# A change to a kernel

A Trainium2 kernel in raw Bass. Each change is traced through the code before it is run; then its result is given, and at the end why.

## The inputs

From the reference program:

~~~python
kernel_name = 'mk_macaron_d2_jaxref_r8_9049d6'
~~~

The reference program's inputs, by name, type and shape:

~~~text
L0_attn_x: float32 [2, 512, 256]
L0_attn_Wq: float32 [128, 256]
L0_attn_Wk: float32 [128, 256]
L0_attn_Wv: float32 [256, 256]
L0_attn_Wo: float32 [256, 256]
L0_ffn_lut: float32 [16]
L0_ffn_gate_idx: int32 [688, 256]
L0_ffn_up_idx: int32 [688, 256]
L0_ffn_down_idx: int32 [256, 688]
L1_attn_in_proj_w: float32 [1344, 256]
L1_attn_conv_w: float32 [768, 4]
L1_attn_conv_b: float32 [768]
L1_attn_dt_bias: float32 [64]
L1_attn_A_log: float32 [64]
L1_attn_D: float32 [64]
L1_attn_norm_weight: float32 [512]
L1_attn_out_proj_w: float32 [256, 512]
L1_ffn_SU_ug: float32 [256]
L1_ffn_SU_dp: float32 [1024]
L1_ffn_Wscale_ug: float32 [2048]
L1_ffn_Wscale_dp: float32 [256]
L1_ffn_W_up: float32 [1024, 256]
L1_ffn_W_gate: float32 [1024, 256]
L1_ffn_W_down: float32 [256, 1024]
~~~

## The kernel

This version passes the check below. Parts that the changes do not touch are left out, as marked.

~~~python
import concourse.bass as bass
from concourse import mybir
from contextlib import ExitStack
import numpy as np
B = 2
S = 512
D = 256
P = 128
T = S // P
KD = D // P
INTER0 = 688
M0 = -(-INTER0 // P)
LAST0 = INTER0 - (M0 - 1) * P
LUT = 16
INTER1 = 1024
M1 = INTER1 // P
HEADS = 128
TOPK = 32
ROUNDS = TOPK // 8
SETS = 2
GR = 16
G32 = 32
DI = 512
NH = 64
HP = DI // NH
CONVC = 768
CT = CONVC // P
DCONV = 4
LEVELS = 7
NCUM = LEVELS + 3
EPS = 1e-5
LOWEST = -3.0e38
DOWN_DVE = 2
LAG = 2
PHASES = [(kind, b) for kind in ("F0", "A", "F0", "F1", "M", "F1") for b in range(B)]
TILES_OF = {"F0": M0, "F1": M1}
def weave(first, second, every):
    out, rest = [], list(second)
    for i, step in enumerate(first):
        out.append(step)
        if rest and (i + 1) % every == 0:
            out += rest.pop(0)
    return out + sum(rest, [])
def schedule():
    def norm(p):
        return [("stats", p), ("xhat", p), ("front", p)]
    def units(p, m0=0, m1=None):
        return [("unit", p, m) for m in range(m0, TILES_OF[PHASES[p][0]] if m1 is None else m1)]
    def end(p):
        return [("tail", p), ("resid", p)]
    pool_lookups = [("lookpool", i, q) for i in range(DOWN_DVE, M0 // 2) for q in range(4)]
    out = norm(0) + [("look", 0)] + norm(1) + pool_lookups + [("butterfly",), ("look", 1), ("foldug", 0)]
    for m in range(M0):
        out += units(0, m, m + 1)
        out += [("look", m + 2)] if m + 2 < M0 else [("lookdown", m + 2 - M0)]
        out += [("foldug", m + 1)] + (units(1, m, m + 1) if m < 4 else [])
    out += [("foldug", 7)]
    out += end(0) + [("stats", 2), ("xhat", 2), ("folddn", 0)] + units(1, 4, 5) + [("front", 2)]
    out += [("folddn", i) for i in range(1, 4)] + [("clear",), ("proj", 0)]
    out += [("keys", 0, 0), ("turn", 0), ("keys", 0, 1)] + [("split", 0)] + [("keys", 0, 2), ("keys", 0, 3)] + units(1, 5)
    out += [("qt", 0), ("hots", 0)] + end(1) + [("stats", 3), ("xhat", 3), ("gather", 0), ("front", 3)]
    out += [("keys", 1, 0), ("keys", 1, 1), ("values", 0), ("turn", 1), ("keys", 1, 2), ("keys", 1, 3), ("proj", 1), ("split", 1), ("hots", 1), ("qt", 1)]
    for n in range(2 * SETS):
        for g in range(GR + LAG):
            out += [("att", n, g)]
            if n and 1 <= g <= T:
                out += [("ot", n - 1, g - 1)]
            if g == 6 and n + 1 < 2 * SETS:
                out += [("gather", n + 1)]
            if n + 2 < 2 * SETS and g in (2, 4, 6, 8):
                out += [("keys", n + 2, (g - 2) // 2)]
            if g == 9 and n + 1 < 2 * SETS:
                out += [("values", n + 1)]
            if g == 10 and n + 2 < 2 * SETS:
                out += [("turn", n + 2)]
            if g == 12 and n + 2 < 2 * SETS:
                out += [("split", n + 2), ("hots", n + 2)]
            if n == 2 and g == 10:
                out += [("oT", 0), ("tail", 2), ("resid", 2), ("stats", 4), ("xhat", 4)]
            if n == 2 and g == 15:
                out += [("front", 4)]
            if n == 3 and g >= 6 and g % 2 == 0:
                out += units(4, (g - 6) // 2, (g - 6) // 2 + 1)
    out += [("ot", 3, t) for t in range(T)] + [("oT", 1), ("tail", 3), ("resid", 3), ("tail", 4), ("stats", 5), ("xhat", 5)]
    out += [("resid", 4), ("front", 5), ("stats", 6), ("xhat", 6)] + units(5, 0, 2) + [("front", 6)] + units(5, 2)
    out += [("wsplit", m) for m in range(5)] + [("tail", 5), ("resid", 5)] + units(6, 0, 1) + [("stats", 7), ("xhat", 7)]
    for m in range(1, M1):
        out += ([("wsplit", m + 4)] if m + 4 < M1 else []) + units(6, m, m + 1)
        out += [("front", 7)] if m == 4 else []
    out += units(7, 0, 1) + end(6) + [("stats", 8), ("xhat", 8)] + units(7, 1, 3) + [("front", 8)]
    def scan_front(b, fill):
        return [("dt", b)] + [("conv", b, c) for c in range(3)] + fill[0] + [("ratio", b)] \
            + [("conv", b, c) for c in range(3, CT)] + [("z", b, t) for t in range(T)] + fill[1] \
            + [("G", b)] + [("xt", b, t) for t in range(T)] + [("cum", b, i) for i in range(NCUM // 2)] + fill[2]
    def scan_levels(b):
        steps = []
        for t in range(T):
            steps += [("y0", b, t)] + [("lev", b, t, lv) for lv in range(LEVELS)]
            steps += [("off", b, t)] if t else []
            steps += [("st", b, t)] if t < T - 1 else []
            steps += [("yg", b, t)]
        return steps
    def scan_end(b):
        return [("rr", b)] + [("yT", b, t) for t in range(T)]
    def single(steps):
        return [[step] for step in steps]
    out += scan_front(0, [[], units(7, 3, 4), units(7, 4, 5)])
    out += weave(scan_levels(0), single(units(7, 5)) + [end(7)], 8)
    out += scan_end(0) + [("stats", 9), ("xhat", 9), ("front", 9)]
    out += scan_front(1, [end(8) + [("stats", 10), ("xhat", 10)], [("front", 10)] + units(10, 0, 1), units(10, 1, 2)])
    out += weave(scan_levels(1), single(units(10, 2)) + [end(10)], 6)
    out += scan_end(1) + end(9) + norm(11) + units(11) + end(11)
    return out
SCHEDULE = schedule()
NORMS = [s[1] for s in SCHEDULE if s[0] == "stats"]
UNITS = [s[1:] for s in SCHEDULE if s[0] == "unit"]
def constants():
    ident = np.eye(P, dtype=np.float32)
    had = np.array([[1.0]], np.float32)
    while had.shape[0] < P:
        had = np.block([[had, had], [had, -had]]).astype(np.float32)
    t = np.arange(P)
    cum = np.zeros((NCUM, P, P), np.float32)
# ... lines 124 to 133 left out
    cum[LEVELS + 2] = 1.0
    rows = t
    q, g = (rows // 32) % 2, rows % 32
    slot = np.zeros((P, GR, 4), np.float32)
    slot[rows, g // 2, 2 * q + g % 2] = 1.0
    iota32 = np.broadcast_to(np.arange(32, dtype=np.float32), (P, 32))
    return np.concatenate([
        ident, had, -had,
        cum.transpose(1, 0, 2).reshape(P, -1),
# ... lines 143 to 145 left out
C_ID, C_H, C_NH = 0, P, 2 * P
C_CUM = 3 * P
C_PAIR = C_CUM + NCUM * P
C_SLOT = C_PAIR + LEVELS * P
C_IOTA = C_SLOT + GR * 4
C_ALL = C_IOTA + 32
def psum_uses():
    uses, count, ring = {}, [0] * 8, [0]
    def use(bank, *name):
        count[bank] += 1
        uses[name] = (bank, count[bank])
    def scan(*name):
        use(4 + ring[0] % 4, *name)
        ring[0] += 1
    for kind, *at in SCHEDULE:
# ... lines 161 to 196 left out
        elif kind in ("conv", "dt", "z", "xt", "cum", "lev", "off", "st", "yT"):
            scan(kind, *at)
    return uses
COPY_AT = {6: 0, 10: 1, 14: 2, 17: 3}
PROJ = ("k0", "v00", "v01", "k1", "v10", "v11", "q0", "q1")
def program(nc, x, cst, gu_idx, down_idx, lut, w_ug, w_dn, su_ug, su_dp, ws_ug, ws_dp,
# ... lines 203 to 205 left out
    ALU, ACT = mybir.AluOpType, mybir.ActivationFunctionType
    AX = mybir.AxisListType
    USES = psum_uses()
    ctx = ExitStack()
    with ctx:
        def sb(name, shape, dt=f32):
            return ctx.enter_context(nc.sbuf_tensor(name, shape, dt))
        def overlaid(*tensors):
            handles = []
            for name, shape, dt in tensors[:-1]:
                with nc.sbuf_tensor(name, shape, dt) as handle:
                    handles.append(handle)
            return handles + [sb(*tensors[-1])]
        def sem(name):
            return ctx.enter_context(nc.semaphore(name))
        bank = [ctx.enter_context(nc.psum_tensor(f"bank{i}", [P, 512], f32)) for i in range(8)]
        CST = sb("CST", [P, C_ALL])
        IDENT = CST[:, C_ID:C_ID + P]
        HAD, NHAD = CST[:, C_H:C_H + P], CST[:, C_NH:C_NH + P]
        SLOT = CST[:, C_SLOT:C_SLOT + GR * 4]
        IOTA = CST[:, C_IOTA:C_IOTA + 32]
        X = sb("X", [P, B * T, D])
        XH = sb("XH", [P, T, D])
        XT, XTH = zip(*[overlaid((f"XT{b}", [P, KD, S], f32), (f"XTH{b}", [P, KD, S], f32r)) for b in range(B)])
        STAT = sb("STAT", [P, T, 6])
        MV = sb("MV", [P, T, 2])
        VEPS = sb("VEPS", [P, T])
        RSTD = sb("RSTD", [P, T])
        NHALF = sb("NHALF", [P, T])
        WUGL, WGHOST = overlaid(("WUGL", [P, M1, KD, 2, P], f32r), ("WGHOST", [P, 2 * KD * INTER0 + M0 * D], f32))
        WGU = WGHOST[:, 0:2 * KD * INTER0]
        WDOWN = WGHOST[:, 2 * KD * INTER0:]
        WUG, WUGH = overlaid(("WUG", [P, KD, 2 * INTER1], f32), ("WUGH", [P, KD, 2 * INTER1], f32r))
        WDN = sb("WDN", [P, M1, D])
        HT = [sb(f"HT{b}", [P, M1, S]) for b in range(B)]
        SG = [sb(f"SG{i}", [P, S]) for i in range(2)]
        WSUG = sb("WSUG", [P, 2 * M1])
        WSUG16 = sb("WSUG16", [P, 2 * M1])
        SUUG = sb("SUUG", [P, KD])
        SUDP = sb("SUDP", [P, M1])
        WO = sb("WO", [P, 2, D])
        WOUT = sb("WOUT", [P, 4, D])
        NW = sb("NW", [P, 4])
        CW = sb("CW", [P, CT, DCONV])
        CB = sb("CB", [P, CT])
        DTB = sb("DTB", [P, NH])
        NEGA = sb("NEGA", [P, NH])
        SKIP = sb("SKIP", [P, NH])
        USIZE = 23800
        XTLB, U = overlaid(("XTL", [P, B, KD, S], f32r), ("U", [P, USIZE], f32))
        XTL = [XTLB[:, b] for b in range(B)]
        cur = [0]
        def part(n):
            cur[0] += n
            assert cur[0] <= USIZE, cur[0]
            return U[:, cur[0] - n:cur[0]]
        def ht(b, at, n):
            return HT[b][:, :, :].rearrange("p a b -> p (a b)")[:, at:at + n]
        NIDX = 2 * KD * INTER0 + M0 * D
        CHUNK = 2 * KD * P
        LUTB = sb("LUTB", [P, LUT])
        LUTX = sb("LUTX", [P, LUT // 2])
        cur[0] = 0
        IDX = part(NIDX)
        MASK = [part(CHUNK) for _ in range(4)]
        SEL = [part(CHUNK) for _ in range(7)]
        TERM = [part(CHUNK) for _ in range(2)]
        WUGRAW = [part(2 * INTER1) for _ in range(KD)]
        WDNRAW = [part(4 * D) for _ in range(2)]
        BUTTER = [part(4 * D) for _ in range(2)]
        WSDP = part(D)
        cur[0] = 0
        WQKV = part(KD * 8 * P).rearrange("p (k n) -> p k n", k=KD)
        WQT = part(KD * P).rearrange("p (k n) -> p k n", k=KD)
        QS = [[part(S) for _ in range(SETS)] for _ in range(B)]
        KEYS = [[part(S) for _ in range(SETS)] for _ in range(B)]
        V = [[[part(S) for _ in range(2)] for _ in range(SETS)] for _ in range(B)]
        QM = [part(S) for _ in range(B)]
        TOP = part(TOPK)
        IDX8 = part(TOPK)
        IA, IB = part(TOPK), part(TOPK)
        IAF, IBF = part(TOPK), part(TOPK)
        EXPO = [part(TOPK) for _ in range(2)]
        IAT, IBT = part(TOPK), part(TOPK)
        VB = ht(0, 0, 2 * S)
        OHC = ht(0, 2 * S, G32 * 32 // 2).bitcast(bf16)
        OHA = ht(0, 4 * S, G32 * 16)
        OHB = part(G32 * 4 * 32 // 2).bitcast(bf16)
        V3 = [part(S).bitcast(bf16) for _ in range(3)]
        PR = ht(0, 5 * S, G32 * 2 * 16)
        VS = part(G32 * 2)
        AW = [part(GR * P) for _ in range(2)]
        VM = [part(GR * 32) for _ in range(2)]
        E = [ht(1, (5 + i) * S, S) for i in range(3)]
        OC = ht(1, 0, 4 * S).rearrange("p (j s) -> p j s", j=4)
        OH = part(T * D)
        RD, R1 = part(P // SETS), part(P // SETS)
        OT = part(2 * S)
        OTMP = part(D // SETS)
        cur[0] = B * KD * S
        WIN = part(KD * 1344).rearrange("p (k n) -> p k n", k=KD)
        XC = part(CT * S).rearrange("p (c s) -> p c s", c=CT)
        ZS = part(T * DI).rearrange("p (t n) -> p t n", t=T)
        XTOK = part(T * DI).rearrange("p (t n) -> p t n", t=T)
        XDT = [ht(b, 4 * S, T * DI).rearrange("p (t n) -> p t n", t=T) for b in range(B)]
        YT = HT
        BT = part(T * P)
        GM = part(T * LEVELS * P)
        F = part(NCUM * T * NH)
        DTV, DTA = part(T * NH), part(T * NH)
        GCC = part(T)
        W = [part(DI) for _ in range(3)]
        Y = part(DI)
        RF = [part(DI) for _ in range(2)]
        DTU, DTR = RF[0][:, 0:T * NH], RF[0][:, T * NH:2 * T * NH]
        DTP, DTQ = RF[1][:, 0:T * NH], RF[1][:, T * NH:2 * T * NH]
        ST = [part(DI) for _ in range(2)]
        SS = part(T)
        SSM = part(T)
        RR = part(T)
        SQ = part(DI)
        GPR = SQ
        COEF = part(NH)
        HIGH = [XC[:, 2 * i:2 * i + 1, :].rearrange("p o (k h n) -> p (o k) h n", k=KD, h=2) for i in range(2)]
# ... lines 330 to 350 left out
        butter = sem("butter")
        fold_scaled = sem("fold_scaled")
        var_ready = sem("var_ready")
        rstd_ready = sem("rstd_ready")
        xhat_ready = sem("xhat_ready")
        xT_high = sem("xT_high")
        w_high = sem("w_high")
        w_low = sem("w_low")
        w_split = sem("w_split")
        small_ready = sem("small_ready")
        nega_ready = sem("nega_ready")
        oh_zero = sem("oh_zero")
        onehot_ready = sem("onehot_ready")
        vb_ready = sem("vb_ready")
        v_rest_ready = sem("v_rest_ready")
        v3_ready = sem("v3_ready")
        top_ready = sem("top_ready")
        aw_ready = sem("aw_ready")
        vm_ready = sem("vm_ready")
# ... lines 370 to 393 left out
        def full(eng, *name):
            i, n = USES[name]
            eng.wait_ge(bank_full[i], n)
            return bank[i]
        def emptied(*name):
            return bank_free[USES[name][0]]
        def copied(eng, *name):
            i, n = USES[name]
            eng.wait_ge(bank_free[i], n)
        SPLIT = [s[1] for s in SCHEDULE if s[0] == "front" and PHASES[s[1]][0] == "F1"]
        def weights_of(w, m):
            return w[:, :, :].rearrange("p k (h n) -> p k h n", h=2)[:, :, :, m * P:(m + 1) * P]
        def looked_up(eng):
            eng.wait_ge(ghost_w, M0 + DOWN_DVE)
            eng.wait_ge(ghost_w_pool, M0 // 2 - DOWN_DVE)
        @block.sync
        def _(sp):
            sp.dma_start(X[:, 0:T, :], x[0:S, :].rearrange("(t p) d -> p t d", p=P)).then_inc(x_in[0], 16)
            sp.dma_start(LUTB[:, :], lut).then_inc(lut_in, 16)
            gu = IDX[:, 0:2 * KD * INTER0].bitcast(i32)
            sp.dma_start(gu[:, 0:CHUNK], gu_idx[:, 0:CHUNK]).then_inc(gu_first_in, 16)
            sp.dma_start(X[:, T:2 * T, :], x[S:2 * S, :].rearrange("(t p) d -> p t d", p=P)).then_inc(x_in[1], 16)
            sp.dma_start(gu[:, CHUNK:2 * KD * INTER0], gu_idx[:, CHUNK:2 * KD * INTER0]).then_inc(gu_rest_in, 16)
            sp.wait_ge(idx_zero, 1)
            dn = IDX[:, 2 * KD * INTER0:NIDX].bitcast(i32)
            sp.dma_start(dn[:, 0:(M0 - 1) * D].rearrange("p (m n) -> p m n", n=D),
                         down_idx[0:(M0 - 1) * P, :].rearrange("(m p) n -> p m n", p=P)).then_inc(down_idx_in, 16)
            sp.dma_start(dn[0:LAST0, (M0 - 1) * D:M0 * D], down_idx[(M0 - 1) * P:INTER0, :]).then_inc(down_idx_in, 16)
            looked_up(sp)
            sp.dma_start(WQKV, w_qkv).then_inc(attn_w_in, 16)
            sp.dma_start(WQT, w_qt).then_inc(attn_w_in, 16)
            if ("tail", 3, 1) in USES:
                copied(sp, "tail", 3, 1)
                sp.dma_start(WIN, w_in).then_inc(win_in, 16)
            last = max(name[1] for name in USES if name[0] == "tail")
            for p in (last - 1, last):
                for j in range(2):
                    copied(sp, "tail", p, j)
            sp.dma_start(out.rearrange("(t p) d -> p t d", p=P), X[:, :, :]).then_inc(out_done, 16)
            sp.wait_ge(out_done, 16)
        WLIST = [(b, t, lv) for b in range(B) for t in range(T) for lv in range(LEVELS + (t < T - 1))]
        def wcount(b, t, lv):
            return WLIST.index((b, t, lv))
        def wname(n):
            b, t, lv = WLIST[n]
            return ("lev", b, t, lv) if lv < LEVELS else ("st", b, t)
        @block.gpsimd
        def _(pool):
            pool.memset(IDX[:, 2 * KD * INTER0 + (M0 - 1) * D:NIDX], 0.0).then_inc(idx_zero, 1)
            steps = [0]
            def link(ins):
                steps[0] += 1
                ins.then_inc(pool_step, 1)
                pool.wait_ge(pool_step, steps[0])
            link(pool.memset(NHALF[:, :], -0.5))
            def lookup(i, q):
                if (i, q) == (DOWN_DVE, 0):
                    pool.wait_ge(down_idx_in, 32)
                    pool.wait_ge(lut_in, 16)
                at = 2 * KD * INTER0 + i * CHUNK
                w = WDOWN[:, i * CHUNK:(i + 1) * CHUNK]
                for k in range(4 * q, 4 * q + 4):
                    term = TERM[k % 2] if k else w
                    link(nc.gpsimd.tensor_scalar(term, IDX[:, at:at + CHUNK].bitcast(i32), float(k), LUTB[:, k:k + 1],
                                                 ALU.is_equal, ALU.mult))
                    if k == LUT - 1:
# ... lines 460 to 462 left out
            def butterfly():
# ... lines 464 to 466 left out
                nc.gpsimd.tensor_tensor(tmp[0], hd[0], hd[1], ALU.add)
                link(nc.gpsimd.tensor_tensor(tmp[1], hd[0], hd[1], ALU.subtract))
                for h in range(2):
                    nc.gpsimd.tensor_tensor(hd[h][:, 0:2, :], tmp[h][:, 0:2, :], tmp[h][:, 2:4, :], ALU.add)
                    link(nc.gpsimd.tensor_tensor(hd[h][:, 2:4, :], tmp[h][:, 0:2, :], tmp[h][:, 2:4, :], ALU.subtract))
                for h in range(2):
                    link(nc.gpsimd.tensor_tensor(tmp[h][:, 0:4:2, :], hd[h][:, 0:4:2, :], hd[h][:, 1:4:2, :], ALU.add))
                    nc.gpsimd.tensor_tensor(tmp[h][:, 1:4:2, :], hd[h][:, 0:4:2, :], hd[h][:, 1:4:2, :],
                                            ALU.subtract).then_inc(butter, 1)
                pool.wait_ge(small_in, 16 * 11)
                nc.gpsimd.tensor_scalar(WSUG16[:, :], WSUG[:, :], 1.0 / 16.0, None, ALU.mult).then_inc(small_ready, 1)
# ... lines 478 to 480 left out
            def clear():
                looked_up(pool)
                copied(pool, "foldug", 7)
                nc.gpsimd.memset(OHB, 0.0).then_inc(oh_zero, 1)
                for i in range(2):
                    nc.gpsimd.memset(VM[i], 0.0).then_inc(oh_zero, 1)
                pool.wait_ge(oh_zero, 3)
                for i in range(2):
                    vm = VM[i].rearrange("p (g c) -> p g c", g=GR)
                    for sl in range(4):
                        nc.gpsimd.memset(vm[32 * sl:32 * sl + 32, :, 5 * sl:5 * sl + 1], 1.0).then_inc(oh_zero, 1)
                pool.wait_ge(oh_zero, 11)
            def split_values(n, k):
                pool.wait_ge(vb_ready, 2 * n + k)
                if k == 1:
                    nc.gpsimd.tensor_tensor(VB, VB, V3[0], ALU.subtract).then_inc(v_rest_ready, 1)
                else:
                    nc.gpsimd.tensor_tensor(V3[2], VB, V3[1], ALU.subtract).then_inc(v3_ready, 1)
            def time_steps(b):
                pool.wait_ge(ratio_ready, b + 1)
# ... lines 501 to 568 left out
        def _(act):
            steps = [0]
            def link(ins):
                steps[0] += 1
                ins.then_inc(act_step, 1)
                act.wait_ge(act_step, steps[0])
# ... lines 575 to 587 left out
            act.dma_start(CB[:, :], conv_b).then_inc(small_in, 16)
            act.dma_start(DTB[:, :], dt_bias).then_inc(small_in, 16)
            act.dma_start(SKIP[:, :], skip_d).then_inc(small_in, 16)
            act.dma_start(NEGA[:, :], a_log).then_inc(nega_ready, 16)
            act.dma_start(CST[:, C_CUM:C_ALL], cst[:, C_CUM:C_ALL]).then_inc(tables_in, 16)
            def take_xT(p):
                kind, b = PHASES[p]
                for k in range(KD):
                    src = full(act, "xT", p, k)
                    if kind == "F1":
                        nc.scalar.activation(XTH[b][:, k, :], src[:, :], ACT.Copy).then_inc(xT_high, 1)
                    else:
                        nc.scalar.activation(XT[b][:, k, :], src[:, :], ACT.Copy).then_inc(emptied("xT", p, k), 1)
            def high_weights(m):
                if m == 0:
                    full(act, "tail", 3, 1)
                nc.scalar.activation(HIGH[m % 2].bitcast(f32r), weights_of(WUG, m), ACT.Copy).then_inc(w_high, 1)
                act.wait_ge(w_low, m + 1)
                nc.scalar.activation(weights_of(WUGH, m), HIGH[m % 2].bitcast(f32r), ACT.Copy).then_inc(w_split, 1)
            def take_projections(b):
                lo, hi = slice(0, 64), slice(64, P)
                for name in PROJ:
                    src = full(act, name, b)
                    s = int(name[1])
                    if name[0] == "k":
                        dst, func, scale = KEYS[b][s], ACT.Copy, -1.0
                    elif name[0] == "v":
                        dst, func, scale = V[b][s][int(name[2])], ACT.Copy, 1.0
                    else:
                        dst, func, scale = QS[b][s], ACT.Relu, -1.0
# ... lines 618 to 620 left out
            def silu_gate(p, m):
                kind = PHASES[p][0]
                u = UNITS.index((p, m))
                rows = LAST0 if (kind == "F0" and m == M0 - 1) else P
                if u >= 2:
                    copied(act, "up", *UNITS[u - 2])
                src = full(act, "gate", p, m)
                if kind == "F0":
                    ins = nc.scalar.activation(SG[u % 2][0:rows, :], src[0:rows, :], ACT.Silu)
                else:
                    if m == 0:
                        act.wait_ge(small_ready, 1)
                    ins = nc.scalar.activation(SG[u % 2][:, :], src[:, :], ACT.Silu,
                                               scale=WSUG16[:, M1 + m:M1 + m + 1])
                ins.then_inc(emptied("gate", p, m), 1)
            def attend(n, g):
# ... lines 637 to 647 left out
                if j is not None:
                    if n and j == 0:
                        full(act, "ot", n - 1, T - 1)
                    src = full(act, "O", n, j)
                    nc.scalar.activation(OC[:, j, :], src[:, :], ACT.Copy).then_inc(emptied("O", n, j), 1)
            def silu_conv(b, c):
                copied(act, "conv", b, c)
                nc.scalar.activation(XC[:, c, :], XC[:, c, :], ACT.Silu).then_inc(xc_ready, 1)
            for kind, *at in SCHEDULE:
                if kind == "front":
                    take_xT(*at)
                elif kind == "foldug":
# ... lines 660 to 662 left out
                    src = full(act, "foldug", *at)
                    nc.scalar.activation(WUG[:, c, n * 512:(n + 1) * 512], src[:, :], ACT.Copy,
                                         scale=SUUG[:, c:c + 1]).then_inc(emptied("foldug", *at), 1)
                elif kind == "folddn":
                    i = at[0]
                    src = full(act, "folddn", i)
                    link(nc.scalar.activation(WDN[:, 2 * i, :], src[:, 0:D], ACT.Copy, scale=SUDP[:, 2 * i:2 * i + 1]))
                    nc.scalar.activation(WDN[:, 2 * i + 1, :], src[:, D:2 * D], ACT.Copy,
                                         scale=SUDP[:, 2 * i + 1:2 * i + 2]).then_inc(emptied("folddn", i), 1)
                elif kind == "clear":
                    act.wait_ge(nega_ready, 16)
                    nc.scalar.activation(NEGA[:, :], NEGA[:, :], ACT.Exp).then_inc(nega_ready, 1)
                elif kind == "wsplit":
                    high_weights(*at)
                elif kind == "unit":
                    silu_gate(*at)
                elif kind == "proj":
                    take_projections(*at)
                elif kind == "att":
                    attend(*at)
                elif kind == "oT":
                    ot = OT.rearrange("p (k n) -> p k n", k=2)
                    for k in range(2):
                        src = full(act, "oT", at[0], k)
                        nc.scalar.activation(ot[:, k, :], src[:, :], ACT.Copy).then_inc(emptied("oT", at[0], k), 1)
                elif kind == "conv":
                    b, c = at
# ... lines 690 to 703 left out
                elif kind == "G":
                    src = full(act, "BT", *at)
                    nc.scalar.activation(BT, src[:, :], ACT.Copy).then_inc(emptied("BT", *at), 1)
                elif kind == "xt":
                    src = full(act, "xt", *at)
                    nc.scalar.activation(XTOK[:, at[1], :], src[:, :], ACT.Copy).then_inc(emptied("xt", *at), 1)
                elif kind == "cum":
                    b, i = at
# ... lines 712 to 720 left out
                elif kind == "yT":
                    b, t = at
                    src = full(act, "yT", b, t)
                    nc.scalar.activation(YT[b][:, t, :], src[:, :], ACT.Copy).then_inc(emptied("yT", b, t), 1)
        @block.vector
        def _(dve):
            steps = [0]
            def link(ins):
                steps[0] += 1
                ins.then_inc(dve_step, 1)
                dve.wait_ge(dve_step, steps[0])
# ... lines 732 to 754 left out
            def stats(p):
                b = PHASES[p][1]
                if p < B:
                    dve.wait_ge(x_in[b], 16)
                for t in range(T):
                    ins = nc.vector.bn_stats(STAT[:, t, :], X[:, b * T + t, :])
                link(ins)
                for t in range(T):
                    ins = nc.vector.bn_aggr(MV[:, t, :], STAT[:, t, :])
                link(ins)
                nc.vector.tensor_scalar(VEPS[:, :], MV[:, :, 1], EPS, None, ALU.add).then_inc(var_ready, 1)
            def xhat(p):
                b = PHASES[p][1]
                i = NORMS.index(p)
                dve.wait_ge(rstd_ready, i + 1)
                if i:
                    full(dve, "xT", NORMS[i - 1], 0)
                    full(dve, "xT", NORMS[i - 1], 1)
                for t in range(T):
                    nc.vector.tensor_scalar(XH[:, t, :], X[:, b * T + t, :], MV[:, t, 0:1], RSTD[:, t:t + 1],
                                            ALU.subtract, ALU.mult).then_inc(xhat_ready, 1)
            def low_xT(p):
                b = PHASES[p][1]
                for k in range(KD):
                    src = full(dve, "xT", p, k)
                    dve.wait_ge(xT_high, KD * SPLIT.index(p) + k + 1)
                    nc.vector.tensor_tensor(XTL[b][:, k, :], src[:, :], XTH[b][:, k, :].bitcast(f32),
                                            ALU.subtract).then_inc(emptied("xT", p, k), 1)
            def low_weights(m):
                if (m + 1) * 2 * KD * P <= 2 * KD * INTER0:
                    full(dve, "up", 5, M0 - 1)
                else:
                    full(dve, "tail", 5, 1)
                dve.wait_ge(w_high, m + 1)
                nc.vector.tensor_tensor(WUGL[:, m], weights_of(WUG, m), HIGH[m % 2], ALU.subtract).then_inc(w_low, 1)
            def residual(p):
                kind, b = PHASES[p]
                if kind == "M":
                    dve.wait_ge(rr_ready, b + 1)
                for j in range(2):
                    src = full(dve, "tail", p, j)
                    if kind == "M":
                        for i in range(2):
# ... lines 798 to 802 left out
                    else:
                        scale = {"F0": 0.5, "A": 1.0, "F1": 0.5 / 32.0}[kind]
                        xs = X[:, b * T + 2 * j:b * T + 2 * j + 2, :].rearrange("p t d -> p (t d)")
                        ins = nc.vector.scalar_tensor_tensor(xs, src[:, :], scale, xs, ALU.mult, ALU.add)
                    if j == 0:
                        ins.then_inc(emptied("tail", p, 0), 1)
                        dve.wait_ge(emptied("tail", p, 0), USES[("tail", p, 0)][1])
                    else:
                        ins.then_inc(emptied("tail", p, 1), 1)
                        dve.wait_ge(emptied("tail", p, 1), USES[("tail", p, 1)][1])
            iota_b = IOTA.unsqueeze(1).to_broadcast([P, G32, 32])
            iota_a = CST[:, C_IOTA:C_IOTA + 16].unsqueeze(1).to_broadcast([P, G32, 16])
            def pick_keys(n, r):
                b, s = n // SETS, n % SETS
                if r == 0:
                    copied(dve, f"k{s}", b)
                keys = KEYS[b][s]
                eight = slice(8 * r, 8 * r + 8)
                link(nc.vector.max(TOP[:, eight], keys))
                nc.vector.max_index(IDX8.bitcast(u32)[:, eight], TOP[:, eight], keys)
                if r < ROUNDS - 1:
                    link(nc.vector.match_replace(keys, TOP[:, eight], keys, LOWEST))
                else:
                    nc.vector.tensor_scalar(EXPO[n % 2], TOP, TOP[:, 0:1], None, ALU.subtract).then_inc(top_ready, 1)
                    dve.wait_ge(top_ready, n + 1)
            def one_hots(n):
# ... lines 829 to 851 left out
            def turn_values(n):
                b, s = n // SETS, n % SETS
                if n:
                    dve.wait_ge(v3_ready, n)
                vb = VB.rearrange("p (c a g) -> p c a g", c=2, a=16)
                for c in range(2):
                    copied(dve, f"v{s}{c}", b)
                    ins = nc.vector.transpose(vb[:, c, :, :], V[b][s][c].rearrange("p (a b) -> p a b", b=32))
                link(ins)
                if n:
                    full(dve, "gat", n - 1, 1)
                nc.vector.tensor_copy(V3[0], VB).then_inc(vb_ready, 1)
            def second_part(n):
                dve.wait_ge(v_rest_ready, n + 1)
                nc.vector.tensor_copy(V3[1], VB).then_inc(vb_ready, 1)
            def pick_values(n):
                oha = OHA.rearrange("p (g a) -> p g a", a=16)
# ... lines 869 to 913 left out
            def ffn_unit(p, m):
# ... lines 915 to 921 left out
                else:
                    if m == 0:
                        dve.wait_ge(small_ready, 1)
                    ins = nc.vector.scalar_tensor_tensor(HT[b][:, m, :], src[:, :], WSUG16[:, m:m + 1],
                                                         SG[u % 2][:, :], ALU.mult, ALU.mult)
                ins.then_inc(emptied("up", p, m), 1)
            def heads(ap):
                return ap.rearrange("p (h c) -> p h c", c=HP)
            f4 = F.rearrange("p (i t h) -> p i t h", i=NCUM, t=T)
            def spread(tab, t):
                return f4[:, tab, t, :].unsqueeze(2).to_broadcast([P, NH, HP])
            def convolve(b):
                for c in range(CT):
                    dve.wait_ge(conv_ready, CT * b + c + 1)
                    src = full(dve, "conv", b, c)
                    for back in range(1, DCONV):
                        ins = nc.vector.scalar_tensor_tensor(
                            XC[:, c, back:S], src[:, 0:S - back], CW[:, c, DCONV - 1 - back:DCONV - back],
                            XC[:, c, back:S], ALU.mult, ALU.add)
                        if back < DCONV - 1:
                            link(ins)
                    ins.then_inc(emptied("conv", b, c), 1)
            def time_steps(b):
                src = full(dve, "dt", b)
                v3 = DTV.rearrange("p (t h) -> p t h", t=T)
                nc.vector.tensor_tensor(v3, src[:, 0:T * NH].rearrange("p (t h) -> p t h", t=T),
                                        DTB[:, :].unsqueeze(1).to_broadcast([P, T, NH]), ALU.add)\
                    .then_inc(emptied("dt", b), 1)
                copied(dve, "dt", b)
                nc.vector.tensor_scalar(DTA.bitcast(i32), DTV.bitcast(i32), 0x7FFFFFFF, None, ALU.bitwise_and).then_inc(dtabs_ready, 1)
            def mask_products(b):
                src = full(dve, "G", b)
                gm = GM.rearrange("p (t l c) -> p t l c", t=T, l=LEVELS)
                pair = CST[:, C_PAIR:C_PAIR + LEVELS * P].rearrange("p (l c) -> p l c", l=LEVELS)
                link(nc.vector.tensor_tensor(GPR.rearrange("p (t c) -> p t c", t=T), src[:, :].rearrange("p (t c) -> p t c", t=T),
                                             IDENT.unsqueeze(1).to_broadcast([P, T, P]), ALU.mult))
                link(nc.vector.tensor_reduce(GCC, GPR.rearrange("p (t c) -> p t c", t=T), AX.X, ALU.add))
                for t in range(T):
                    ins = nc.vector.tensor_tensor(gm[:, t], src[:, t * P:(t + 1) * P].unsqueeze(1).to_broadcast([P, LEVELS, P]),
                                                  pair, ALU.mult)
                ins.then_inc(emptied("G", b), 1)
            v3 = DTV.rearrange("p (t h) -> p t h", t=T)
            def own_term(b, t):
                if t == 0:
                    for i in range(NCUM // 2):
                        copied(dve, "cum", b, i)
                link(nc.vector.scalar_tensor_tensor(COEF, v3[:, t, :], GCC[:, t:t + 1], SKIP[:, :], ALU.mult, ALU.add))
                link(nc.vector.tensor_tensor(heads(Y), heads(XTOK[:, t, :]), COEF.unsqueeze(2).to_broadcast([P, NH, HP]), ALU.mult))
            rf_of = []
            def span(name, t, i, tab):
                src = full(dve, *name)
                nc.vector.tensor_tensor(heads(RF[i % 2]), heads(src[:, :]), spread(tab, t), ALU.mult).then_inc(emptied(*name), 1)
                if i:
                    add_span()
                rf_of.append((name, RF[i % 2]))
            def add_span():
                name, rf = rf_of.pop()
                copied(dve, *name)
                link(nc.vector.tensor_tensor(Y, Y, rf, ALU.add))
            def state(b, t):
                src = full(dve, "st", b, t)
                if t == 0:
                    nc.vector.tensor_copy(ST[0], src[:, :]).then_inc(emptied("st", b, t), 1)
                else:
                    link(nc.vector.tensor_tensor(heads(ST[t % 2]), heads(ST[(t - 1) % 2]), spread(LEVELS + 2, t), ALU.mult))
                    nc.vector.tensor_tensor(ST[t % 2], ST[t % 2], src[:, :], ALU.add).then_inc(emptied("st", b, t), 1)
                copied(dve, "st", b, t)
            for kind, *at in SCHEDULE:
                if kind == "stats":
                    stats(*at)
                elif kind == "xhat":
                    xhat(*at)
                elif kind == "front" and PHASES[at[0]][0] == "F1":
                    low_xT(*at)
                elif kind == "wsplit":
                    low_weights(*at)
                elif kind == "look":
                    m = at[0]
                    if m < 2:
                        dve.wait_ge((gu_first_in, gu_rest_in)[m], 16)
                    n = 2 * KD * (LAST0 if m == M0 - 1 else P)
                    lookup(m, WGU[:, m * CHUNK:m * CHUNK + n], m * CHUNK, n)
                elif kind == "lookdown":
                    i = at[0]
                    if i == 0:
                        dve.wait_ge(down_idx_in, 32)
                    lookup(M0 + i, WDOWN[:, i * CHUNK:(i + 1) * CHUNK], 2 * KD * INTER0 + i * CHUNK, CHUNK)
                elif kind == "unit":
                    ffn_unit(*at)
# ... lines 1011 to 1072 left out
        def _(pe):
            def begin(*name):
                i, n = USES[name]
                if n > 1:
                    pe.wait_ge(bank_free[i], n - 1)
                return bank[i]
            def done(ins, *name):
                ins.then_inc(bank_full[USES[name][0]], 1)
            def front(p):
                pe.wait_ge(xhat_ready, T * (NORMS.index(p) + 1))
                for k in range(KD):
                    dst = begin("xT", p, k)
                    for t in range(T):
                        ins = nc.tensor.transpose(dst[:, t * P:(t + 1) * P], XH[:, t, k * P:(k + 1) * P], IDENT)
                    done(ins, "xT", p, k)
            def projections(b):
                if b == 0:
                    pe.wait_ge(attn_w_in, 32)
                at = {"q0": 0, "q1": 1, "k0": 2, "k1": 3, "v00": 4, "v01": 5, "v10": 6, "v11": 7}
                for n in PROJ:
                    dst = begin(n, b)
                    for k in range(KD):
                        ins = nc.tensor.matmul(dst[:, :], WQKV[:, k, at[n] * P:(at[n] + 1) * P], XT[b][:, k, :],
                                               start=(k == 0), stop=(k == KD - 1))
                    done(ins, n, b)
            def queries(b):
                dst = begin("qt", b)
                for t in range(T):
                    for k in range(KD):
                        ins = nc.tensor.matmul(dst[:, t * P:(t + 1) * P], XT[b][:, k, t * P:(t + 1) * P], WQT[:, k, :],
                                               start=(k == 0), stop=(k == KD - 1))
                done(ins, "qt", b)
            def ffn_unit(p, m):
                kind, b = PHASES[p]
                rows = LAST0 if (kind == "F0" and m == M0 - 1) else P
                if m == 0:
                    for k in range(KD):
                        copied(pe, "xT", p, k)
                if p < B:
                    pe.wait_ge(ghost_w, m + 1)
                if p == 6:
                    pe.wait_ge(w_split, m + 1)
                for i, name in enumerate(("gate", "up")):
                    dst = begin(name, p, m)
                    terms = []
                    for k in range(KD):
                        if kind == "F0":
                            at = m * CHUNK + (i * KD + k) * rows
                            terms += [(WGU[:, at:at + rows], XT[b][:, k, :])]
                        else:
                            half = 1 - i
                            at = m * P + half * INTER1
                            high, low = WUGH[:, k, at:at + P], WUGL[:, m, k, half, :]
                            x_high, x_low = XTH[b][:, k, :], XTL[b][:, k, :]
                            terms += [(high, x_high), (high, x_low), (low, x_high)]
                    for t, (w, xt) in enumerate(terms):
                        ins = nc.tensor.matmul(dst[0:rows, :], w, xt, start=(t == 0), stop=(t == len(terms) - 1))
                    done(ins, name, p, m)
            def gather(n):
                pe.wait_ge(onehot_ready, n + 1)
                pe.wait_ge(v3_ready, n + 1)
                v3 = [v.rearrange("p (c a g) -> p c a g", c=2, a=16) for v in V3]
                for i in range(2):
                    dst = begin("gat", n, i)
                    for g in range(16):
                        gg = 16 * i + g
                        for k in range(3):
                            ins = nc.tensor.matmul(dst[:, g * 32:(g + 1) * 32], OHB[:, gg * P:(gg + 1) * P],
                                                   v3[k][:, :, :, gg], start=(k == 0), stop=(k == 2))
                    done(ins, "gat", n, i)
            def attend(n, step):
                b, s = n // SETS, n % SETS
                if step == 0:
                    pe.wait_ge(aw_ready, n + 1)
# ... lines 1147 to 1152 left out
                if step >= LAG:
                    g = step - LAG
                    copied(pe, "arg", n, g)
                    dst = begin("O", n, g // 4) if g % 4 == 0 else bank[USES[("O", n, g // 4)][0]]
                    at = 32 * (g % 4)
                    ins = nc.tensor.matmul(dst[at:at + 32, :], VM[n % 2][:, g * 32:(g + 1) * 32], E[(n * GR + g) % 3],
# ... lines 1159 to 1163 left out
            def turn_sums(n, t):
                if t == 0:
                    copied(pe, "O", n, 3)
                dst = begin("ot", n, t)
                for j in range(4):
                    ins = nc.tensor.transpose(dst[:, j * P:(j + 1) * P], OC[:, j, t * P:(t + 1) * P], IDENT)
                done(ins, "ot", n, t)
            def tail(p):
                kind, b = PHASES[p]
                if kind == "F0":
# ... lines 1174 to 1201 left out
            for kind, *at in SCHEDULE:
# ... lines 1203 to 1237 left out
                elif kind == "oT":
                    b = at[0]
                    pe.wait_ge(oh_ready, T * SETS * (b + 1))
                    for k in range(2):
                        dst = begin("oT", b, k)
# ... lines 1243 to 1328 left out
def kernel(**inputs):
    import concourse.bacc as _bacc
    from concourse.bass_utils import run_bass_kernel_spmd as _run
    inp = {k: np.asarray(v) for k, v in inputs.items()}
    def rows(w, k):
        return np.ascontiguousarray(w.reshape(k, P, -1).transpose(1, 0, 2))
    def spread(v):
        return np.ascontiguousarray(np.broadcast_to(v, (P, v.shape[0])))
    def dup(w, s):
        return np.concatenate([w[64 * s:64 * s + 64]] * 2, axis=0).T
# ... lines 1339 to 1373 left out
    for name, a in arrays.items():
        a = np.ascontiguousarray(a)
        maps[f"in_{name}"] = a
        args.append(nc.dram_tensor(f"in_{name}", a.shape, mybir.dt.from_np(a.dtype), kind="ExternalInput").ap())
    out = nc.dram_tensor("out_0_dram", (B * S, D), mybir.dt.float32, kind="ExternalOutput").ap()
# ... lines 1379 to 1382 left out
~~~

## The check

Each version is built for the chip and then run in the instruction-level simulator with its race detector on. The run must end, and the outputs must be finite and agree with the reference within bounds. A version can fail by a data race, a semaphore race, a deadlock, NaN or inf, wrong values, a read of memory that it has not written, or a refusal by the build. The simulator fills memory that was never written with NaN and refuses most reads of bytes that still belong to an earlier tile.

## Change 1, to the kernel above

~~~diff
--- before.py
+++ after.py
@@ -77,6 +77,8 @@
                 out += [("split", n + 2), ("hots", n + 2)]
             if n == 2 and g == 10:
                 out += [("oT", 0), ("tail", 2), ("resid", 2), ("stats", 4), ("xhat", 4)]
+            if n == 2 and g < 2 * M0 and g % 2 == 0:
+                out += [("gsplit", g // 2)]
             if n == 2 and g == 15:
                 out += [("front", 4)]
             if n == 3 and g >= 6 and g % 2 == 0:
@@ -111,6 +113,8 @@
     out += weave(scan_levels(1), single(units(10, 2)) + [end(10)], 6)
     out += scan_end(1) + end(9) + norm(11) + units(11) + end(11)
     return out
+def in_parts(p):
+    return p >= 4 and PHASES[p][0] in TILES_OF
 SCHEDULE = schedule()
 NORMS = [s[1] for s in SCHEDULE if s[0] == "stats"]
 UNITS = [s[1:] for s in SCHEDULE if s[0] == "unit"]
@@ -232,7 +236,8 @@
         VEPS = sb("VEPS", [P, T])
         RSTD = sb("RSTD", [P, T])
         NHALF = sb("NHALF", [P, T])
-        WUGL, WGHOST = overlaid(("WUGL", [P, M1, KD, 2, P], f32r), ("WGHOST", [P, 2 * KD * INTER0 + M0 * D], f32))
+        WUGL, WGUH, WGHOST = overlaid(("WUGL", [P, M1, KD, 2, P], f32r), ("WGUH", [P, 2 * KD * INTER0], f32r),
+                                      ("WGHOST", [P, 2 * KD * INTER0 + M0 * D], f32))
         WGU = WGHOST[:, 0:2 * KD * INTER0]
         WDOWN = WGHOST[:, 2 * KD * INTER0:]
         WUG, WUGH = overlaid(("WUG", [P, KD, 2 * INTER1], f32), ("WUGH", [P, KD, 2 * INTER1], f32r))
@@ -252,8 +257,9 @@
         NEGA = sb("NEGA", [P, NH])
         SKIP = sb("SKIP", [P, NH])
         USIZE = 23800
-        XTLB, U = overlaid(("XTL", [P, B, KD, S], f32r), ("U", [P, USIZE], f32))
+        XTLB, LOWS, U = overlaid(("XTL", [P, B, KD, S], f32r), ("LOWS", [P, B * KD * S + 2 * KD * INTER0], f32r), ("U", [P, USIZE], f32))
         XTL = [XTLB[:, b] for b in range(B)]
+        WGUL = LOWS[:, B * KD * S:]
         cur = [0]
         def part(n):
             cur[0] += n
@@ -277,9 +283,12 @@
         cur[0] = 0
         WQKV = part(KD * 8 * P).rearrange("p (k n) -> p k n", k=KD)
         WQT = part(KD * P).rearrange("p (k n) -> p k n", k=KD)
+        V = [[[part(S) for _ in range(2)] for _ in range(SETS)] for _ in range(B)]
+        cur_v = B * KD * S + 2 * KD * INTER0
+        HIGHG = [U[:, cur_v + i * CHUNK:cur_v + (i + 1) * CHUNK] for i in range(2)]
+        assert cur_v + 2 * CHUNK <= cur[0]
         QS = [[part(S) for _ in range(SETS)] for _ in range(B)]
         KEYS = [[part(S) for _ in range(SETS)] for _ in range(B)]
-        V = [[[part(S) for _ in range(2)] for _ in range(SETS)] for _ in range(B)]
         QM = [part(S) for _ in range(B)]
         TOP = part(TOPK)
         IDX8 = part(TOPK)
@@ -357,6 +366,9 @@
         w_high = sem("w_high")
         w_low = sem("w_low")
         w_split = sem("w_split")
+        g_high = sem("g_high")
+        g_low = sem("g_low")
+        g_split = sem("g_split")
         small_ready = sem("small_ready")
         nega_ready = sem("nega_ready")
         oh_zero = sem("oh_zero")
@@ -400,7 +412,9 @@
         def copied(eng, *name):
             i, n = USES[name]
             eng.wait_ge(bank_free[i], n)
-        SPLIT = [s[1] for s in SCHEDULE if s[0] == "front" and PHASES[s[1]][0] == "F1"]
+        SPLIT = [s[1] for s in SCHEDULE if s[0] == "front" and in_parts(s[1])]
+        def ghost_tile(m):
+            return slice(m * CHUNK, m * CHUNK + 2 * KD * (LAST0 if m == M0 - 1 else P))
         def weights_of(w, m):
             return w[:, :, :].rearrange("p k (h n) -> p k h n", h=2)[:, :, :, m * P:(m + 1) * P]
         def looked_up(eng):
@@ -422,8 +436,8 @@
             looked_up(sp)
             sp.dma_start(WQKV, w_qkv).then_inc(attn_w_in, 16)
             sp.dma_start(WQT, w_qt).then_inc(attn_w_in, 16)
-            if ("tail", 3, 1) in USES:
-                copied(sp, "tail", 3, 1)
+            if ("up", 5, M0 - 1) in USES:
+                copied(sp, "up", 5, M0 - 1)
                 sp.dma_start(WIN, w_in).then_inc(win_in, 16)
             last = max(name[1] for name in USES if name[0] == "tail")
             for p in (last - 1, last):
@@ -594,10 +608,18 @@
                 kind, b = PHASES[p]
                 for k in range(KD):
                     src = full(act, "xT", p, k)
-                    if kind == "F1":
+                    if in_parts(p):
                         nc.scalar.activation(XTH[b][:, k, :], src[:, :], ACT.Copy).then_inc(xT_high, 1)
                     else:
                         nc.scalar.activation(XT[b][:, k, :], src[:, :], ACT.Copy).then_inc(emptied("xT", p, k), 1)
+            def high_ghost(m):
+                if m == 0:
+                    act.wait_ge(vb_ready, 2 * (B * SETS - 1) + 1)
+                at = ghost_tile(m)
+                high = HIGHG[m % 2][:, 0:at.stop - at.start].bitcast(f32r)
+                nc.scalar.activation(high, WGU[:, at], ACT.Copy).then_inc(g_high, 1)
+                act.wait_ge(g_low, m + 1)
+                nc.scalar.activation(WGUH[:, at], high, ACT.Copy).then_inc(g_split, 1)
             def high_weights(m):
                 if m == 0:
                     full(act, "tail", 3, 1)
@@ -672,6 +694,8 @@
                 elif kind == "clear":
                     act.wait_ge(nega_ready, 16)
                     nc.scalar.activation(NEGA[:, :], NEGA[:, :], ACT.Exp).then_inc(nega_ready, 1)
+                elif kind == "gsplit":
+                    high_ghost(*at)
                 elif kind == "wsplit":
                     high_weights(*at)
                 elif kind == "unit":
@@ -780,6 +804,11 @@
                     dve.wait_ge(xT_high, KD * SPLIT.index(p) + k + 1)
                     nc.vector.tensor_tensor(XTL[b][:, k, :], src[:, :], XTH[b][:, k, :].bitcast(f32),
                                             ALU.subtract).then_inc(emptied("xT", p, k), 1)
+            def low_ghost(m):
+                at = ghost_tile(m)
+                dve.wait_ge(g_high, m + 1)
+                nc.vector.tensor_tensor(WGUL[:, at], WGU[:, at], HIGHG[m % 2][:, 0:at.stop - at.start],
+                                        ALU.subtract).then_inc(g_low, 1)
             def low_weights(m):
                 if (m + 1) * 2 * KD * P <= 2 * KD * INTER0:
                     full(dve, "up", 5, M0 - 1)
@@ -991,8 +1020,10 @@
                     stats(*at)
                 elif kind == "xhat":
                     xhat(*at)
-                elif kind == "front" and PHASES[at[0]][0] == "F1":
+                elif kind == "front" and in_parts(at[0]):
                     low_xT(*at)
+                elif kind == "gsplit":
+                    low_ghost(*at)
                 elif kind == "wsplit":
                     low_weights(*at)
                 elif kind == "look":
@@ -1110,21 +1141,27 @@
                         copied(pe, "xT", p, k)
                 if p < B:
                     pe.wait_ge(ghost_w, m + 1)
+                if p == 4:
+                    pe.wait_ge(g_split, m + 1)
                 if p == 6:
                     pe.wait_ge(w_split, m + 1)
                 for i, name in enumerate(("gate", "up")):
                     dst = begin(name, p, m)
                     terms = []
                     for k in range(KD):
+                        x_high, x_low = XTH[b][:, k, :], XTL[b][:, k, :]
                         if kind == "F0":
                             at = m * CHUNK + (i * KD + k) * rows
-                            terms += [(WGU[:, at:at + rows], XT[b][:, k, :])]
+                            at = slice(at, at + rows)
+                            if p < B:
+                                terms += [(WGU[:, at], XT[b][:, k, :])]
+                                continue
+                            high, low = WGUH[:, at], WGUL[:, at]
                         else:
                             half = 1 - i
                             at = m * P + half * INTER1
                             high, low = WUGH[:, k, at:at + P], WUGL[:, m, k, half, :]
-                            x_high, x_low = XTH[b][:, k, :], XTL[b][:, k, :]
-                            terms += [(high, x_high), (high, x_low), (low, x_high)]
+                        terms += [(high, x_high), (high, x_low), (low, x_high)]
                     for t, (w, xt) in enumerate(terms):
                         ins = nc.tensor.matmul(dst[0:rows, :], w, xt, start=(t == 0), stop=(t == len(terms) - 1))
                     done(ins, name, p, m)
~~~

### Trace

1. The diff, hunk by hunk:
 - schedule: `("gsplit", g // 2)` at n == 2 for g = 0, 2, ..., 10 (M0 = 6).
 - `in_parts(p)`: phases 4, 5, 6, 7, 10, 11.
 - WGUH is overlaid on WGHOST (2752 words, f32r).
 - LOWS is overlaid on U, and WGUL = LOWS[2048:4800].
 - V moves ahead of QS and KEYS; HIGHG[0..1] are views of U from word 4800.
 - Semaphores g_high, g_low and g_split are added.
 - SPLIT is built from in_parts; `ghost_tile` is added.
 - The WIN load now waits for `copied(sp, "up", 5, M0 - 1)` instead of tail 3.
 - ACT: take_xT, high_ghost and their dispatch.
 - DVE: low_ghost and dispatch.
 - PE: a g_split wait at p == 4, and three-term products for F0 phases 4 and 5.

2. Word map of U during attention. WQKV = 2·8·128 = 2048 words, 0..2048. WQT is 2048..2304. V is eight pieces of 512, 2304..6400. cur_v = 2048 + 2752 = 4800, so HIGHG is 4800..5312 and 5312..5824. The assertion 5824 <= 6400 holds. QS, KEYS and V together still end at 10496, so later parts keep their offsets.

3. Could ACT write V over lookup data still in use? IDX takes 0..4288, MASK 4288..6336, and SEL and TERM run to 10944. V in 2304..6400 is filled from the v0/v1 banks after PE passes `pe.wait_ge(attn_w_in, 32)`. SP issues those DMAs only after `looked_up(sp)`. The union of words is the same as before the move, and that wait covers it.

4. Does ACT's first HIGHG write overtake a read of V? HIGHG covers parts of V[1][0][0], V[1][0][1] and V[1][1][0]. high_ghost(0) has `act.wait_ge(vb_ready, 2 * (B * SETS - 1) + 1)`, value 7. Two increments per set reach 7 at `nc.vector.tensor_copy(V3[0], VB).then_inc(vb_ready, 1)` of set 3, after the linked transposes of V[1][1]. turn(3) sits at n = 1, g = 10, so every V read is over.

5. Does low_ghost write WGUL onto live words? Tile 0 is U 2048..2560, which holds WQT, read by PE in queries(1). turn_values(3) contains `full(dve, "gat", n - 1, 1)`, so DVE has seen gather(2) done. PE issues gather(2) after qt 1, and matmuls complete in program order per the Trainium skill's page on TensorE. V words were last read by DVE itself, before the vb_ready signal that g_high descends from.

6. The handshake, by hand. m = 0: ACT writes HIGHG[0], g_high = 1; DVE waits 1, subtracts, g_low = 1; ACT waits 1, writes WGUH tile 0, g_split = 1. m = 2 reuses HIGHG[0] only after g_low has reached 2, which DVE raises only after g_high 2, and ACT raises that with an activation issued after its own copy of tile 0. m = 5: the tile is words 2560..2752 (LAST0 = 48), and the counts reach 6. Both engines meet gsplit at the same schedule place, so no crossed wait appears in the printed lines.

7. In-place WGUH over WGU: could PE of phase 1 still read WGU? Phase 1 units end before end(1), and DVE consumed their up banks long before issuing g_low. ACT writes WGUH after that g_low. PE at p == 4 waits g_split m + 1, which also follows g_low; phase 5 comes after all six on PE. Every part is written before it is read.

8. x in parts for phases 4 and 5. The order of fronts in the schedule is 4, 5, 6, 7, 10, 11, matching SPLIT; front 4 expects xT_high 1 and 2. XTL[0] lies over WQKV words 0..1024; low_xT(4) waits for PE's transposes, issued after proj 1. bank_free for xT is now raised once by DVE instead of once by ACT, so counts agree.

9. WIN load. WIN occupies 2048..4736. It waits until up(5, 5) has been copied, which follows PE's last WGUL read. That DMA is safe against WGUL, but the old tail 3 wait was moved for one writer. Which other later writers touch 2048..4800?

10. Scan layout: cur = 2048, WIN = 2·1344 = 2688 words up to 4736, XC = 3072 words, 4736..7808. `HIGH = [XC[:, 2 * i:2 * i + 1, :]...` puts HIGH[0] at 4736..5248 and HIGH[1] at 5760..6272. WGUL ends at 4800. HIGH[0] therefore shares 64 words, 4736..4800, with WGUL indices 2688..2752.

11. Who reads those indices? For m = 5, rows = 48, `at = m * CHUNK + (i * KD + k) * rows`: up (i = 1) with k = 0 is 2656..2704, with k = 1 is 2704..2752. So the `low` operands of up(5, 5) are partly in HIGH[0]'s words.

12. Who orders ACT's first write of HIGH[0] behind that read? The schedule has `units(5, 2)` and then `("wsplit", m)` for m = 0..4, with tail 5 only afterwards. high_weights(0) waits on `full(act, "tail", 3, 1)`, long met, and then writes `HIGH[m % 2].bitcast(f32r)`. The ACT step before it, silu_gate(5, 5), waits for `gate` of (5, 5) and for `copied(act, "up", *UNITS[u - 2])`, that is (5, 3). Nothing there waits for up(5, 5), whose six matmuls come after the gate's on PE.

13. Might DVE's guard close it? low_weights(0) has `full(dve, "up", 5, M0 - 1)`, but that precedes the DVE subtraction, and DVE itself waits `w_high`, which ACT raises after writing HIGH[0]. The guard sits downstream of the offending write. Engines synchronise only through semaphores, as the Trainium skill's architecture overview says, so ACT writing 4736..4800 and PE reading 4736..4800 are unordered. As gate(5, 5) fills, ACT does one Silu over 512 columns while PE still runs six up matmuls whose `low` terms are third and sixth; overlap in time is plausible too.

14. Remaining: HIGH[1] (5760..6272) touches HIGHG's end, 5760..5824, which was finished by ACT and DVE before g_split 6. WUGL over WGUH is guarded for m = 0..4 by up(5, 5) and by tail 5 for later tiles. These are ordered.

15. Weighing: the new allocations, handshakes and counts hold, and the DMA wait was moved correctly. One older writer was left on the tail 3 wait, ACT's HIGH[0] at wsplit 0, over the last 64 words of WGUL that PE's up(5, 5) still reads. No semaphore path joins the two on any schedule. A wrong value could follow, but the race detector should meet the unordered pair first. The forecast is a data race.

Verdict before the run: it fails with a data race (chance of passing: 5 in 100).

### Result

The version read memory that it had not written, or went out of bounds.

~~~text
RuntimeError: Attempt to read data for sbuf tensor LOWS (id: 41) accessed memory that's potentially conflicting with
  - U (line 216, 
~~~

## Trying a fix

Steps 10 to 13 found this fault. The message, cut after "U (line 216,", reports a LOWS read conflicting with U: up(5, 5)'s `low` operand against HIGH[0] over words 4736..4800. ACT must wait for that read's completion before high_weights(0) writes; later guards come too late.

~~~diff
--- before.py
+++ after.py
@@ -624,4 +624,5 @@
                 if m == 0:
                     full(act, "tail", 3, 1)
+                    full(act, "up", 5, M0 - 1)
                 nc.scalar.activation(HIGH[m % 2].bitcast(f32r), weights_of(WUG, m), ACT.Copy).then_inc(w_high, 1)
                 act.wait_ge(w_low, m + 1)
~~~

The bank_full count of up(5, 5) rises after its last matmul, so HIGH[0] is written only after the last WGUL read. PE needs w_split first in phase 6, and the unit's gate and bank waits are met by earlier ACT and DVE work, so no cycle appears. No allocation or increment changes. The residual risk is another overlap hidden behind the early stop, or one in left-out lines. Chance of passing: 87 in 100.

The patched version passed the check.

The pass confirms that the added wait is enough in the simulator; the patched version was not run on a chip. It cures the fault: ACT's first HIGH[0] write can no longer overlap the matmuls of up(5, 5). That overlap is what it gives up. The retained tail 3 wait adds no order, since PE completes tail 3 earlier. The message names LOWS and U, not up(5, 5) or HIGH[0]; those come from the code. Placing HIGH[0] beyond WGUL would be another mend.

## Why change 1 failed

Storage may be written under a second name only after the last read under the first has completed. The check's refusal of bytes that belong to another tile supplies the ownership rule, and the code shows the missing order. Before the change, F0 units took weights from WGHOST and no FFN unit read this part of U, so the tail 3 wait was enough.

On the chip the two accesses would be unordered too, and the Trainium skill's architecture page calls unsynchronised access to one memory a real hazard: the product could take weights from phase 6's split.

The trace in hindsight. Steps 10 to 13 reach the real fault.

Step 15 went wrong in choosing how the fault shows: "the race detector should meet the unordered pair first". That was assumed, not checked. The check says that the simulator "refuses most reads of bytes that still belong to an earlier tile", and LOWS and U are two names over the same bytes through `overlaid`. If ACT's U write lands before PE's LOWS read, that refusal can stop the run at the read itself.

Step 13 called the overlap in time "plausible" but did not carry it into the forecast of how the run would fail. The patched version adds one wait and changes nothing else, and it passed.

To carry over. When a change lays a new named tensor over an old scratch region, recheck the wait of every later writer of that region against the new tensor's last reader. Where the overlay uses two names, a late read can be refused as another tensor's data rather than reported as a race.
